# A change to a kernel

A Trainium2 kernel in Tile for eight cores. Each change is traced through the code before it is run; then its result is given, and at the end why.

## The inputs

From the reference program:

~~~python
kernel_name = 'mk_xattn_ffn_d1_seqx_r4_3e3110'
~~~

The reference program's inputs, by name, type and shape, before any split over the cores:

~~~text
x: bfloat16 [1, 2048, 256]
ctx_1024: bfloat16 [1, 1601, 256]
L0_xattn_Wq: bfloat16 [256, 256]
L0_xattn_bq: bfloat16 [256]
L0_xattn_Wk: bfloat16 [256, 256]
L0_xattn_bk: bfloat16 [256]
L0_xattn_Wv: bfloat16 [256, 256]
L0_xattn_bv: bfloat16 [256]
L0_xattn_Wo: bfloat16 [256, 256]
L0_xattn_bo: bfloat16 [256]
L0_ffn_W_in: bfloat16 [256, 1024]
L0_ffn_b_in: bfloat16 [1024]
L0_ffn_W_out: bfloat16 [1024, 256]
L0_ffn_b_out: bfloat16 [256]
~~~

## The kernel

This version passes the check below.

~~~python
import numpy as np
import ml_dtypes
from concourse import bass, bass_isa, library_config, mybir
from concourse.libnrt import PhysicalAddress
from concourse.replica_groups import get_dma_mask_from_physical, logical_to_physical_core_id
F32 = mybir.dt.float32
F32R = mybir.dt.float32r
BF = mybir.dt.bfloat16
ALU = mybir.AluOpType
ACT = mybir.ActivationFunctionType
AX = mybir.AxisListType
I16 = mybir.dt.int16
L=2048
def slot_freqs(s):
    if s:
        return [(s+128*k,kind,2.0) for k in range(16) for kind in (0,1)]
    o=[(128*k,0,1.0 if k in(0,8) else 2.0) for k in range(9)]+[(128*k,1,2.0) for k in range(1,8)]
    return o+[(64+128*k,kind,2.0) for k in range(8) for kind in (0,1)]
def make_tables():
    t1=np.arange(128); t2=np.arange(16)
    F1=np.zeros((128,128)); F1inv=np.zeros((128,128))
    for s in range(64):
        if s==0:
            F1[:,0]=1; F1[:,1]=(-1.0)**t1
            F1inv[0]=1; F1inv[1]=(-1.0)**t1
        else:
            F1[:,2*s]=np.cos(2*np.pi*s*t1/128); F1[:,2*s+1]=-np.sin(2*np.pi*s*t1/128)
            F1inv[2*s]=np.cos(2*np.pi*s*t1/128); F1inv[2*s+1]=-np.sin(2*np.pi*s*t1/128)
    G=np.zeros((8,128,2,2,128))
    TA=np.zeros((8,128,2,2,16))
    CT=np.zeros((8,128,2,2,128))
    AB=np.zeros((8,128,2,2,2,16))
    G1=np.zeros((8,128,2,2,8,8)); G2=np.zeros((8,128,2,2,8,8))
    tau1=np.arange(16); tau2=np.arange(128)
    for r in range(8):
        for g in range(2):
            for sl in range(4):
                s=8*r+4*g+sl
                for i,(f,kind,c) in enumerate(slot_freqs(s)):
                    p=32*sl+i
                    w=2*np.pi*f/L
                    for R in range(8):
                        for tp in range(2):
                            th=w*(2*R+tp)
                            k0=16*R+8*g+2*sl
                            if s==0:
                                comp=0 if f%128==0 else 1
                                G[r,k0+comp,g,tp,p]=np.cos(th) if kind==0 else -np.sin(th)
                            elif kind==0:
                                G[r,k0,g,tp,p]=np.cos(th); G[r,k0+1,g,tp,p]=np.sin(th)
                            else:
                                G[r,k0,g,tp,p]=-np.sin(th); G[r,k0+1,g,tp,p]=np.cos(th)
                    CT[r,p,g,0]=np.cos(w*tau2); CT[r,p,g,1]=np.sin(w*tau2)
                    C=np.cos(128*w*tau1); S=np.sin(128*w*tau1)
                    cc=c/L/256
                    if kind==0:
                        TA[r,p,g,0]=cc*C; TA[r,p,g,1]=-cc*S
                    else:
                        sg=1.0 if f<1024 else -1.0
                        TA[r,p,g,0]=sg*cc*S; TA[r,p,g,1]=sg*cc*C
                    AB[r,p,g,0,0]=C; AB[r,p,g,0,1]=-S
                    AB[r,p,g,1,0]=S; AB[r,p,g,1,1]=C
                    for R in range(8):
                        for lp in range(2):
                            th=w*(2*R+lp); ct,st=np.cos(th)*c/L,np.sin(th)*c/L
                            re1,re2=(ct,-st) if kind==0 else (-st,-ct)
                            im1,im2=(st,ct) if kind==0 else (ct,-st)
                            if s==0:
                                comp=0 if f%128==0 else 1
                                G1[r,p,g,lp,R,2*sl+comp]=re1; G2[r,p,g,lp,R,2*sl+comp]=re2
                            else:
                                G1[r,p,g,lp,R,2*sl]=re1; G2[r,p,g,lp,R,2*sl]=re2
                                G1[r,p,g,lp,R,2*sl+1]=im1; G2[r,p,g,lp,R,2*sl+1]=im2
    return F1,F1inv,G,TA,CT,AB,G1,G2
def r11(a):
    u = np.ascontiguousarray(np.asarray(a, np.float32)).view(np.uint32)
    u = (u + np.uint32(0x7FF) + ((u >> np.uint32(12)) & np.uint32(1))) & np.uint32(0xFFFFF000)
    return u.view(np.float32)
def input_shard_spec():
    return {
        "L0_ffn_W_in": (None, ("core_a", "core_b", "hbm")),
        "L0_ffn_W_out": (("core_a", "core_b", "hbm"), None),
    }
def kernel(tc, ins, outs):
    nc = tc.nc
    F1, F1inv, G, TA, CT, ABT, G1, G2 = make_tables()
    bf = lambda a: np.ascontiguousarray(a, dtype=np.float32).astype(ml_dtypes.bfloat16)
    c_f1 = nc.inline_tensor(r11(F1), name="c_f1")
    sel = np.tile(np.eye(16, dtype=np.float32), (8, 1))
    c_id = nc.inline_tensor(np.concatenate([np.eye(128, dtype=np.float32), sel], 1), name="c_id")
    F1invp = F1inv.reshape(8, 2, 8, 128).transpose(1, 0, 2, 3).reshape(128, 128)
    c_f1inv = nc.inline_tensor(bf(F1invp), name="c_f1inv")
    rows = np.zeros((8, 3, 128), np.float32)
    rows[0, 0] = F1[100]
    rows[:, 1:] = F1[:100].sum(0)
    rows[0, 1] += F1[100]
    c_f1r = nc.inline_tensor(r11(rows[:, 0]), name="c_f1r")
    hi = bf(rows.reshape(8, 384))
    lo = bf(rows.reshape(8, 384) - hi.astype(np.float32))
    c_row = nc.inline_tensor(np.stack([hi, lo], 1), name="c_row")
    Gv = G.reshape(8, 8, 2, 8, 2, 2, 128)
    Gn = np.stack([Gv[:, :, g, :, g] for g in range(2)], 0)
    Gn = Gn.transpose(1, 4, 2, 3, 0, 5).reshape(8, 128, 256)
    c_g = nc.inline_tensor(r11(Gn), name="c_g")
    c_pf = nc.inline_tensor(
        np.concatenate(
            [r11(CT.reshape(8, 128, 512)), TA.reshape(8, 128, 64), ABT.reshape(8, 128, 128)], 2
        ).astype(np.float32),
        name="c_pf",
    )
    WC = CT.transpose(0, 4, 2, 3, 1).reshape(8, 128, 512)
    c_pb = nc.inline_tensor(
        bf(np.concatenate([WC, G1.reshape(8, 128, 256), G2.reshape(8, 128, 256)], 2)), name="c_pb"
    )
    x, ctx, out = ins["x"], ins["ctx_1024"], outs[0]
    w = lambda n: ins["L0_xattn_" + n]
    ff = lambda n: ins["L0_ffn_" + n]
    pid = nc.sync.partition_id()
    with (
        tc.sbuf_pool(name="sb", bufs=1) as sb,
        tc.psum_pool(name="psw", bufs=1) as psw,
    ):
        T = lambda shape, dt, name: sb.tile(shape, dt, name=name)
        xt = T([128, 2, 256], BF, "xt")
        ct = T([128, 2, 256], BF, "ct")
        f1 = T([128, 128], F32R, "f1")
        g_r = T([128, 2, 128], F32R, "g_r")
        pf = T([128, 704], F32R, "pf")
        pb = T([128, 1024], BF, "pb")
        cid = T([128, 144], F32, "cid")
        f1inv = T([128, 128], BF, "f1inv")
        wq = T([128, 2, 256], BF, "wq")
        wk = T([128, 2, 256], BF, "wk")
        wv = T([128, 2, 256], BF, "wv")
        wo = T([128, 2, 256], BF, "wo")
        wi = T([128, 2, 128], BF, "wi")
        wu = T([128, 256], BF, "wu")
        f1k = T([101, 128], F32R, "f1k")
        prow = T([128, 3, 128], BF, "prow")
        brow = T([128, 3, 256], BF, "brow")
        binr = T([8, 128], BF, "binr")
        bo_b = T([128, 256], BF, "bo_b")
        bout_b = T([128, 256], BF, "bout_b")
        dk = T([128, 2, 256], F32R, "dk")
        dq = T([128, 2, 256], F32R, "dq")
        dv = T([128, 2, 258], BF, "dv")
        dw = T([128, 8, 512], BF, "dw")
        dc = T([128, 128], F32, "dc")
        da = T([128, 2, 258], BF, "da")
        dm1 = T([128, 8], F32, "dm1")
        dm2 = T([128, 8], F32, "dm2")
        do = T([128, 8, 2, 256], BF, "do")
        ident, sel16 = cid[:, 0:128], cid[:, 128:144]
        ct_r = pf[:, 0:512].rearrange("p (g x t) -> p g x t", g=2, x=2)
        ta = pf[:, 512:576].bitcast(F32).rearrange("p (g f) -> p g f", g=2)
        abt = pf[:, 576:704].bitcast(F32).rearrange("p (g a f) -> p g a f", g=2, a=2)
        wc = pb[:, 0:512].rearrange("t (g x p) -> t g x p", g=2, x=2)
        g1 = pb[:, 512:768].rearrange("p (g f) -> p g f", g=2)
        g2 = pb[:, 768:1024].rearrange("p (g f) -> p g f", g=2)
        eps = T([128, 1], F32, "eps")
        scr = T([128, 8], F32, "scr")
        orow = T([128, 128], BF, "orow")
        ones_f = T([128, 128], F32, "ones_f")
        q15 = T([128, 8], F32, "q15")
        heat = T([128, 512], BF, "heat")
        nc.vector.memset(eps[:], 1e-5)
        nc.vector.memset(heat[:], 0.0)
        nc.vector.memset(brow[:], 0.0)
        nc.vector.memset(prow[:], 0.0)
        nc.vector.memset(orow[:], 0.0)
        nc.vector.memset(orow[0:1, 0:1], 128.0)
        with tc.manual_schedule(), tc.collective(
            replica_groups=[list(range(8))],
            shared_outs=[dk[:], dq[:], dv[:], dw[:], dc[:], da[:], dm1[:], dm2[:], do[:]],
            sems=16,
        ) as cc:
            sems = iter(list(cc.sems))
            def send(dst, src, **kw):
                sem = next(sems)
                inc = cc.remote_dma_broadcast_einops(dst, src, remote_sem=sem, **kw)
                cc.wait_inc(sem, inc, acquire=[dst])
            E1 = dict(rearrange="R (S g p) c -> S (R p) g c", sizes={"g": 2, "p": 8})
            V, A, PE, PO = nc.vector, nc.scalar, nc.tensor, nc.gpsimd
            mm = PE.matmul
            def warm(n):
                for _ in range(n):
                    mm(p_heat[:], lhsT=heat[:, 0:128], rhs=heat[:], start=True, stop=True)
            dyn = lambda t: t[bass.ds(pid, 1), :, :].rearrange("o p f -> (o p) f")
            wld = lambda n: w(n).rearrange("(k p) c -> p k c", p=128)
            xv = x.rearrange("o (p s) c -> p (o s c)", s=16)
            cv = ctx[0, 0:1600, :].rearrange("(p s) c -> p (s c)", s=16)
            nc.sync.dma_start(out=xt[:].rearrange("p a c -> p (a c)"), in_=xv[:, bass.ds(pid * 512, 512)])
            nc.sync.dma_start(out=ct[0:100, :, :].rearrange("p a c -> p (a c)"), in_=cv[:, bass.ds(pid * 512, 512)])
            nc.sync.dma_start(out=f1k[100:101, :].bitcast(F32), in_=c_f1r[bass.ds(pid, 1), :])
            nc.sync.dma_start(
                out=prow[0:2, :, :].rearrange("o a f -> o (a f)"),
                in_=c_row[bass.ds(pid, 1), :, :].rearrange("o p f -> (o p) f"),
            )
            nc.sync.dma_start(out=pf[:, 0:576].bitcast(F32), in_=dyn(c_pf)[:, 0:576])
            nc.sync.dma_start(out=g_r[:].rearrange("p g f -> p (g f)").bitcast(F32), in_=dyn(c_g))
            nc.sync.dma_start(out=wv[:], in_=wld("Wv"))
            nc.sync.dma_start(out=wo[:], in_=wld("Wo"))
            nc.sync.dma_start(out=wu[:], in_=ff("W_out")[:, :])
            nc.scalar.dma_start(out=f1[:].bitcast(F32), in_=c_f1[:, :])
            nc.scalar.dma_start(out=f1k[0:100, :].bitcast(F32), in_=c_f1[0:100, :])
            nc.scalar.dma_start(out=cid[:], in_=c_id[:, :])
            nc.scalar.dma_start(out=wk[:], in_=wld("Wk"))
            nc.scalar.dma_start(out=wq[:], in_=wld("Wq"))
            PO.dma_start(out=ct[100:101, 0, :], in_=ctx[0, 1600:1601, :])
            for i, n in ((1, "bk"), (0, "bq")):
                PO.dma_start(out=brow[0:2, i, :], in_=w(n)[:].partition_broadcast(2))
            PO.dma_start(out=brow[0:2, 2, :], in_=w("bv")[:].partition_broadcast(2))
            V.memset(ones_f[:], 1.0)
            V.memset(q15[:], 1.0 / 32767.0)
            A.activation(scr[:, 0:1], eps[:], ACT.Sqrt)
            p_heat = psw.tile([128, 512], F32, name="p_heat")
            warm(10)
            st = T([128, 2, 6], F32, "st")
            mv = T([128, 2, 2], F32, "mv")
            sd = T([128, 2], F32, "sd")
            rs = T([128, 2], F32, "rs")
            h = [T([128, 256], F32R, f"h{t}") for t in range(2)]
            ctr = [T([101 - t, 256], F32R, f"ctr{t}") for t in range(2)]
            wkr = T([128, 2, 256], F32R, "wkr")
            wqr = T([128, 2, 256], F32R, "wqr")
            cfr = [T([128, 2, 128], F32R, f"cfr{t}") for t in range(2)]
            uk = [T([128, 256], F32R, f"uk{t}") for t in range(2)]
            hfr = [T([128, 2, 128], F32R, f"hfr{t}") for t in range(2)]
            uq = [T([128, 256], F32R, f"uq{t}") for t in range(2)]
            cfb = T([128, 2, 2, 128], BF, "cfb")
            gb = T([128, 2, 128], BF, "gb")
            idb = T([128, 128], BF, "idb")
            idr = T([128, 128], F32R, "idr")
            woc = T([128, 2, 258], BF, "woc")
            def root(tp):
                A.activation(sd[:, tp : tp + 1], mv[:, tp, 1:2], ACT.Sqrt, bias=eps[:], scale=1.0)
            def norm(tp):
                V.tensor_scalar(
                    out=h[tp][:], in0=xt[:, tp, :], scalar1=mv[:, tp, 0:1], scalar2=rs[:, tp : tp + 1],
                    op0=ALU.subtract, op1=ALU.mult,
                )
            PO.tensor_copy(wkr[:], wk[:])
            PO.tensor_copy(wqr[:], wq[:])
            PO.tensor_copy(idb[:], ident)
            PO.memset(woc[:, :, 256:258], 0.0)
            V.bn_stats(st[:, 0, :], xt[:, 0, :])
            V.bn_aggr(mv[:, 0, :], st[:, 0, :])
            root(0)
            A.copy(ctr[0][:], ct[0:101, 0, :])
            V.bn_stats(st[:, 1, :], xt[:, 1, :])
            V.reciprocal(rs[:, 0:1], sd[:, 0:1])
            V.bn_aggr(mv[:, 1, :], st[:, 1, :])
            root(1)
            A.copy(ctr[1][:], ct[0:100, 1, :])
            norm(0)
            V.reciprocal(rs[:, 1:2], sd[:, 1:2])
            norm(1)
            with tc.psum_pool(name="ps1", bufs=1) as ps1:
                PP = lambda shape, name: ps1.tile(shape, F32, name=name)
                p_uk = [PP([128, 256], f"p_uk{t}") for t in range(2)]
                p_uq = [PP([128, 256], f"p_uq{t}") for t in range(2)]
                p_cf = [PP([128, 2, 128], f"p_cf{t}") for t in range(2)]
                p_hf0 = PP([128, 2, 128], "p_hf0")
                p_hf = [p_hf0, p_cf[0]]
                def dft_x(tp):
                    for dh in range(2):
                        mm(
                            p_hf[tp][:, dh, :], lhsT=h[tp][:, dh * 128 : dh * 128 + 128], rhs=f1[:],
                            start=True, stop=True,
                        )
                    V.tensor_copy(hfr[tp][:], p_hf[tp][:])
                def dft_c(tp):
                    for dh in range(2):
                        mm(
                            p_cf[tp][:, dh, :], lhsT=ctr[tp][:, dh * 128 : dh * 128 + 128],
                            rhs=(f1k[:], f1[0:100, :])[tp], start=True, stop=True,
                        )
                    A.copy(cfr[tp][:], p_cf[tp][:])
                def project(p, tp, src, wr, dst, cp):
                    for dh in range(2):
                        mm(p[tp][:], lhsT=src[tp][:, dh, :], rhs=wr[:, dh, :], start=False, stop=dh == 1)
                    cp(dst[tp][:], p[tp][:])
                def sendkq(d, u, tp):
                    send(d[64 * tp : 64 * tp + 64], u[tp][:], **E1)
                def bias_q(tp):
                    mm(p_uq[tp][:], lhsT=orow[:], rhs=brow[:, 0, :], start=True, stop=False)
                def bias_k(tp):
                    mm(p_uk[tp][:], lhsT=prow[:, 1 + tp, :], rhs=brow[:, 1, :], start=True, stop=False)
                dft_c(0)
                dft_x(0)
                dft_c(1)
                bias_k(0)
                bias_k(1)
                project(p_uk, 0, cfr, wkr, uk, A.copy)
                sendkq(dk, uk, 0)
                dft_x(1)
                project(p_uk, 1, cfr, wkr, uk, A.copy)
                sendkq(dk, uk, 1)
                bias_q(0)
                bias_q(1)
                project(p_uq, 0, hfr, wqr, uq, V.tensor_copy)
                sendkq(dq, uq, 0)
                project(p_uq, 1, hfr, wqr, uq, A.copy)
                sendkq(dq, uq, 1)
                warm(1)
                for tp in range(2):
                    V.tensor_copy(cfb[:, :, tp, :], cfr[tp][:].bitcast(F32))
                PO.memset(wi[:, 0, 0:2], 0.0)
                nm = T([128, 2], F32, "nm")
                PO.memset(pf[:, 576:578].bitcast(F32), 0.0)
                PO.memset(pb[:, 0:2], 0.0)
                PO.tensor_copy(gb[:], g_r[:].bitcast(F32))
                PO.tensor_copy(idr[:], ident)
                PO.tensor_scalar(out=nm[:], in0=mv[:, :, 0], scalar1=-1.0, scalar2=None, op0=ALU.mult)
                nc.sync.dma_start(out=wi[:], in_=ff("W_in").rearrange("(k p) c -> p k c", p=128))
                nc.sync.dma_start(out=pf[:, 576:704].bitcast(F32), in_=dyn(c_pf)[:, 576:704])
                nc.sync.dma_start(out=pb[:], in_=dyn(c_pb))
                nc.sync.dma_start(out=bo_b[:], in_=w("bo")[:].partition_broadcast(128))
                nc.sync.dma_start(out=bout_b[:], in_=ff("b_out")[:].partition_broadcast(128))
                nc.sync.dma_start(out=f1inv[:], in_=c_f1inv[:, :])
                nc.sync.dma_start(out=binr[:], in_=ff("b_in").rearrange("(j p) -> j p", p=128))
            with tc.psum_pool(name="ps", bufs=1) as ps:
                def P(shape, name, dt=F32, tag="A", bufs=5):
                    return ps.tile(shape, dt, name=name, tag=tag, bufs=bufs)
                wos = T([128, 2], F32, "wos")
                wom = T([128, 2], F32, "wom")
                vfb = T([128, 2, 256], BF, "vfb")
                wsrc = T([128, 256], BF, "wsrc")
                bcol = T([128, 8], F32, "bcol")
                wmine = T([128, 512], BF, "wmine")
                am = T([128, 2], F32, "am")
                sc = T([128, 2], F32, "sc")
                isc = T([128, 2], F32, "isc")
                wtmp = T([128, 2, 256], I16, "wtmp")
                wib = T([128, 256], BF, "wib")
                def scale_w(i, src):
                    V.tensor_reduce(out=am[:, i : i + 1], in_=src, axis=AX.X, op=ALU.max, apply_absolute_value=True)
                    V.tensor_scalar(
                        out=isc[:, i : i + 1], in0=am[:, i : i + 1], scalar1=1e-8, scalar2=1.0 / 127.0,
                        op0=ALU.max, op1=ALU.mult,
                    )
                    V.reciprocal(sc[:, i : i + 1], isc[:, i : i + 1])
                def quant_w(eng, i, src, dst):
                    eng.tensor_scalar(
                        out=wtmp[:, i, :], in0=src, scalar1=sc[:, i : i + 1], scalar2=None, op0=ALU.mult
                    )
                    eng.tensor_scalar(
                        out=dst, in0=wtmp[:, i, :], scalar1=isc[:, i : i + 1], scalar2=None, op0=ALU.mult
                    )
                scale_w(1, wu[:])
                V.reduce_sum(wos[:], wo[:], axis=AX.X)
                quant_w(PO, 1, wu[:], wmine[:, 256:512])
                zk = T([128, 2, 256], F32, "zk")
                pq = T([128, 2], F32, "pq")
                junk = T([128, 2, 256], F32, "junk")
                taq = T([128, 2, 32], F32R, "taq")
                p_vf = [P([128, 256], f"p_vf{ch}") for ch in range(2)]
                def values(ch):
                    for dh in range(2):
                        mm(
                            p_vf[ch][:], lhsT=wv[:, dh, ch * 128 : ch * 128 + 128],
                            rhs=cfb[:, dh].rearrange("p t f -> p (t f)"), start=dh == 0, stop=False,
                        )
                    mm(
                        p_vf[ch][:], lhsT=brow[:, 2, ch * 128 : ch * 128 + 128],
                        rhs=prow[:, 1:3, :].rearrange("p t f -> p (t f)"), start=False, stop=True,
                    )
                values(0)
                for g in range(2):
                    p = P([128, 256], f"p_zk{g}")
                    mm(p[:], lhsT=g_r[:, g, :], rhs=dk[:, g, :], start=True, stop=True)
                    A.copy(zk[:, g, :], p[:])
                values(1)
                A.copy(vfb[:, 0, :], p_vf[0][:])
                A.copy(vfb[:, 1, :], p_vf[1][:])
                p_zq = []
                for g in range(2):
                    p = P([128, 256], f"p_zq{g}")
                    mm(p[:], lhsT=g_r[:, g, :], rhs=dq[:, g, :], start=True, stop=True)
                    p_zq.append(p)
                warm(3)
                p_c = P([16, 128], "p_c", tag="S", bufs=2)
                for g in range(2):
                    V.tensor_tensor_reduce(
                        out=junk[:, g, :], in0=p_zq[g][:], in1=zk[:, g, :], scale=1.0, scalar=0.0,
                        op0=ALU.mult, op1=ALU.add, accum_out=pq[:, g : g + 1],
                    )
                    if g == 0:
                        A.activation(taq[:, g, :], ta[:, g, :], ACT.Copy, scale=pq[:, g : g + 1])
                    else:
                        V.tensor_scalar(
                            out=taq[:, g, :], in0=ta[:, g, :], scalar1=pq[:, g : g + 1], scalar2=None, op0=ALU.mult
                        )
                    for xx in range(2):
                        mm(
                            p_c[:], lhsT=taq[:, g, xx * 16 : xx * 16 + 16], rhs=ct_r[:, g, xx, :],
                            start=g == 0 and xx == 0, stop=g == 1 and xx == 1,
                        )
                p_wt = P([128, 256], "p_wt", dt=BF, tag="S", bufs=2)
                for k in range(2):
                    PE.transpose(p_wt[:, k * 128 : k * 128 + 128], wi[:, k, :], idb[:])
                V.tensor_scalar(out=wom[:], in0=wos[:], scalar1=1.0 / 256, scalar2=None, op0=ALU.mult)
                V.tensor_scalar(out=woc[:, :, 256], in0=wos[:], scalar1=1.0 / 256, scalar2=None, op0=ALU.mult)
                V.tensor_scalar(
                    out=woc[:, 0, 0:256], in0=wo[:, 0, :], scalar1=wom[:, 0:1], scalar2=None, op0=ALU.subtract
                )
                cpart = T([16, 128], F32, "cpart")
                A.copy(cpart[:], p_c[:])
                A.copy(wsrc[:], p_wt[:])
                send(dc[:], cpart[:], repeat="R p c -> S (R p) c")
                V.tensor_scalar(
                    out=woc[:, 1, 0:256], in0=wo[:, 1, :], scalar1=wom[:, 1:2], scalar2=None, op0=ALU.subtract
                )
                uv = [T([128, 258], BF, f"uv{t}") for t in range(2)]
                for tp in range(2):
                    p_uv = P([128, 258], f"p_uv{tp}")
                    for ch in range(2):
                        mm(
                            p_uv[:], lhsT=vfb[:, ch, tp * 128 : tp * 128 + 128], rhs=woc[:, ch, :],
                            start=ch == 0, stop=ch == 1,
                        )
                    A.copy(uv[tp][:], p_uv[:])
                    send(dv[64 * tp : 64 * tp + 64], uv[tp][:], **E1)
                bom = T([128, 2], F32, "bom")
                boc = T([128, 256], F32, "boc")
                xc = T([128, 2, 258], F32R, "xc")
                A.activation(junk[:, 0, :], bo_b[:], ACT.Copy, scale=1.0 / 256, accum_out=bom[:, 0:1])
                A.mul(bom[:, 1:2], bom[:, 0:1], -1.0)
                scale_w(0, wsrc[:])
                V.tensor_scalar(out=wtmp[:, 0, :], in0=wsrc[:], scalar1=sc[:, 0:1], scalar2=None, op0=ALU.mult)
                A.activation(wib[:], wtmp[:, 0, :], ACT.Copy, scale=isc[:, 0:1])
                A.activation(boc[:], bo_b[:], ACT.Identity, bias=bom[:, 1:2], scale=1.0)
                warm(2)
                p_s = P([16, 128], "p_s", tag="S", bufs=2)
                mm(p_s[:], lhsT=sel16, rhs=dc[:], start=True, stop=True)
                m16 = T([16, 16], F32, "m16")
                wrk = T([16, 128], F32, "wrk")
                corr = T([16, 128], F32, "corr")
                mblk = T([16, 2, 16, 8], F32, "mblk")
                diag = cid[0:16, 0:16].unsqueeze(2).to_broadcast([16, 16, 8])
                warm(2)
                p_ca = P([128, 128], "p_ca")
                p_cb = P([128, 128], "p_cb")
                V.max(m16[:, 0:8], p_s[:])
                PO.tensor_tensor(
                    out=mblk[:, 0], in0=m16[:, 0:8].unsqueeze(1).to_broadcast([16, 16, 8]), in1=diag, op=ALU.mult
                )
                PO.memset(xc[:, :, 257:258].bitcast(F32), 0.0)
                PO.load_library(library_config._reserved_4)
                V.match_replace(wrk[:], m16[:, 0:8], p_s[:], -3.0e38)
                V.max(m16[:, 8:16], wrk[:])
                V.tensor_tensor(
                    out=mblk[:, 1], in0=m16[:, 8:16].unsqueeze(1).to_broadcast([16, 16, 8]), in1=diag, op=ALU.mult
                )
                A.copy(corr[:], p_s[:])
                A.activation(scr[0:16, 1:2], corr[0:16, 0:1], ACT.Exp, scale=0.0)
                zv = T([128, 2, 258], BF, "zv")
                p_zv = [P([128, 258], f"p_zv{g}") for g in range(2)]
                mm(p_ca[:], lhsT=ones_f[0:16, :], rhs=mblk[:, 0].rearrange("k a b -> k (a b)"), start=True, stop=True)
                p_ct = P([128, 16], "p_ct", tag="S", bufs=2)
                PE.transpose(p_ct[:], corr[:], ident[0:16, 0:16])
                mm(p_cb[:], lhsT=ones_f[0:16, :], rhs=mblk[:, 1].rearrange("k a b -> k (a b)"), start=True, stop=True)
                top = T([128, 16], F32, "top")
                wr2 = T([128, 256], F32, "wr2")
                nmax = T([128, 1], F32, "nmax")
                ex = T([128, 16], F32, "ex")
                V.max(top[:, 0:8], p_ca[:])
                V.match_replace(wr2[:, 0:128], top[:, 0:8], p_ca[:], -3.0e38)
                def residual(lp):
                    V.scalar_tensor_tensor(
                        out=xc[:, lp, 0:256], in0=xt[:, lp, :], scalar=nm[:, lp : lp + 1], in1=boc[:],
                        op0=ALU.add, op1=ALU.add,
                    )
                V.tensor_copy(wr2[:, 128:256], p_cb[:])
                A.mul(nmax[:], top[:, 0:1], -1.0)
                A.activation(ex[:], p_ct[:], ACT.Exp, bias=nmax[:], scale=1.0)
                p_wb = P([128, 256], "p_wb", dt=BF)
                for g in range(2):
                    mm(p_zv[g][:], lhsT=gb[:, g, :], rhs=dv[:, g, :], start=True, stop=True)
                for k in range(2):
                    PE.transpose(p_wb[:, k * 128 : k * 128 + 128], wib[:, k * 128 : k * 128 + 128], idb[:])
                p_bi = P([128, 8], "p_bi", dt=BF, tag="S", bufs=2)
                PE.transpose(p_bi[:], binr[:], idb[0:8, 0:8])
                A.copy(bcol[:], p_bi[:])
                for g in range(2):
                    A.copy(zv[:, g, :], p_zv[g][:])
                A.activation(xc[:, :, 256:257], mv[:, :, 0:1], ACT.Identity, bias=bom[:, 0:1], scale=1.0)
                A.copy(wmine[:, 0:256], p_wb[:])
                V.max(top[:, 8:16], wr2[:])
                wts = T([128, 16], BF, "wts")
                zrow = T([128, 1], F32, "zrow")
                V.scalar_tensor_tensor(
                    out=wts[:], in0=p_ct[:], scalar=top[:, 14:15], in1=ex[:], op0=ALU.is_ge, op1=ALU.mult,
                    accum_out=zrow[:],
                )
                residual(0)
                warm(2)
                p_gw = P([128, 2, 32], "p_gw", tag="S", bufs=2)
                for g in range(2):
                    for xx in range(2):
                        mm(p_gw[:, g, xx * 16 : xx * 16 + 16], lhsT=wc[:, g, xx, :], rhs=wts[:], start=True, stop=True)
                p_z = P([128, 1], "p_z", tag="S", bufs=2)
                mm(p_z[:], lhsT=ones_f[:], rhs=zrow[:], start=True, stop=True)
                warm(2)
                prod = T([128, 4, 32], F32, "prod")
                ab = T([128, 2, 2], F32, "ab")
                ltmp = T([128, 2, 128], BF, "ltmp")
                lz = T([128, 2, 128], BF, "lz")
                ag = T([128, 2, 258], BF, "ag")
                rz = T([128, 1], F32, "rz")
                def spec(g, a):
                    V.tensor_tensor_reduce(
                        out=prod[:, 2 * a + g, :], in0=p_gw[:, g, :], in1=abt[:, g, a, :], scale=1.0, scalar=0.0,
                        op0=ALU.mult, op1=ALU.add, accum_out=ab[:, g, a : a + 1],
                    )
                def lmat(g):
                    V.scalar_tensor_tensor(
                        out=lz[:, g, :], in0=g2[:, g, :], scalar=ab[:, g, 1:2], in1=ltmp[:, g, :],
                        op0=ALU.mult, op1=ALU.add,
                    )
                spec(0, 0)
                spec(1, 0)
                A.activation(ltmp[:, 1, :], g1[:, 1, :], ACT.Copy, scale=ab[:, 1, 0:1])
                spec(0, 1)
                V.tensor_scalar(out=ltmp[:, 0, :], in0=g1[:, 0, :], scalar1=ab[:, 0, 0:1], scalar2=None, op0=ALU.mult)
                spec(1, 1)
                lmat(0)
                lmat(1)
                residual(1)
                for g in range(2):
                    p_ag = P([128, 258], f"p_ag{g}")
                    mm(p_ag[:], lhsT=lz[:, g, :], rhs=zv[:, g, :], start=True, stop=True)
                    if g == 1:
                        V.tensor_copy(ag[:, g, :], p_ag[:])
                    else:
                        A.copy(ag[:, g, :], p_ag[:])
                    send(
                        da[64 * g : 64 * g + 64], ag[:, g, :], rearrange="R (l S p) c -> S (R p) l c",
                        sizes={"l": 2, "p": 8},
                    )
                send(dw[:], wmine[:], repeat="R p c -> S p R c")
                A.activation(scr[:, 2:3], ag[:, 0, 0:1], ACT.Sqrt, scale=0.0)
                p_x2 = [P([128, 258], f"p_x2{lp}") for lp in range(2)]
                p_x2b = [P([128, 256], f"p_x2b{lp}", tag="S", bufs=2) for lp in range(2)]
                for lp in range(2):
                    mm(p_x2[lp][:], lhsT=idr[:], rhs=xc[:, lp, :], start=True, stop=False)
                    mm(p_x2b[lp][:], lhsT=idr[:], rhs=xc[:, lp, 0:256], start=True, stop=False)
                warm(1)
                f1z = T([128, 128], BF, "f1z")
                V.reciprocal(rz[:], p_z[:])
                V.tensor_scalar(out=f1z[:], in0=f1inv[:], scalar1=rz[:], scalar2=None, op0=ALU.mult)
                ss = T([128, 2], F32, "ss")
                amx = T([128, 2], F32, "amx")
                for lp in range(2):
                    mm(p_x2[lp][:], lhsT=f1z[:], rhs=da[:, lp, :], start=False, stop=True)
                    mm(p_x2b[lp][:], lhsT=f1z[:], rhs=da[:, lp, 0:256], start=False, stop=True)
                for lp in range(2):
                    A.activation(junk[:, lp, :], p_x2[lp][:, 0:256], ACT.Square, accum_out=ss[:, lp : lp + 1])
                    V.tensor_reduce(
                        out=amx[:, lp : lp + 1], in_=p_x2b[lp][:], axis=AX.X, op=ALU.max, apply_absolute_value=True
                    )
                warm(6)
                sd2 = T([128, 2], F32, "sd2")
                r2 = T([128, 2], F32, "r2")
                A.activation(sd2[:], ss[:], ACT.Sqrt, bias=eps[:], scale=1.0 / 256)
                A.activation(scr[:, 3:4], sd2[:, 0:1], ACT.Gelu, scale=0.0)
                rx = T([128, 2], F32, "rx")
                V.reciprocal(rx[:], amx[:])
                am1 = T([128, 1], F32, "am1")
                V.tensor_tensor_reduce(
                    out=scr[:, 4:6], in0=sd2[:], in1=rx[:], scale=-32767.0, scalar=-32767.0 * 1e8, op0=ALU.mult,
                    op1=ALU.max, accum_out=am1[:],
                )
                V.reciprocal(r2[:], sd2[:])
                def amax_send(am, dm, name):
                    every = T([128, 1], F32, name + "e")
                    PO.partition_all_reduce(every[:], am[:], channels=128, reduce_op=bass_isa.ReduceOp.max)
                    send(dm[:], every[:], repeat="R p c -> S p (R c)")
                def amax_get(dm, name):
                    s = T([128, 1], F32, name + "s")
                    inv = T([128, 1], F32, name + "inv")
                    V.reduce_max(inv[:], dm[:], axis=AX.X)
                    V.reciprocal(s[:], inv[:])
                    return s, inv
                h2 = T([128, 2, 256], F32, "h2")
                def scale_h2(lp):
                    V.tensor_scalar(
                        out=h2[:, lp, :], in0=p_x2[lp][:, 0:256], scalar1=r2[:, lp : lp + 1], scalar2=None, op0=ALU.mult
                    )
                amax_send(am1, dm1, "m1")
                scale_h2(0)
                scale_h2(1)
                p_ht = [P([128, 256], f"p_ht{ch}") for ch in range(2)]
                for lp in range(2):
                    for ch in range(2):
                        PE.transpose(p_ht[ch][:, lp * 128 : lp * 128 + 128], h2[:, lp, ch * 128 : ch * 128 + 128], ident)
                inv1, s1 = amax_get(dm1, "m1")
                warm(3)
                htmp = T([128, 2, 256], I16, "htmp")
                hq = T([128, 2, 256], BF, "hq")
                V.tensor_scalar(out=htmp[:, 0, :], in0=p_ht[0][:], scalar1=s1[:], scalar2=None, op0=ALU.mult)
                A.activation(htmp[:, 1, :], p_ht[1][:], ACT.Copy, scale=s1[:])
                V.tensor_scalar(out=hq[:, 0, :], in0=htmp[:, 0, :], scalar1=inv1[:], scalar2=None, op0=ALU.mult)
                V.tensor_scalar(
                    out=hq[:, 1, 0:128], in0=htmp[:, 1, 0:128], scalar1=inv1[:], scalar2=None, op0=ALU.mult
                )
                A.activation(hq[:, 1, 128:256], htmp[:, 1, 128:256], ACT.Copy, scale=inv1[:])
                hid = T([128, 8, 256], BF, "hid")
                am2 = T([128, 8], F32, "am2")
                for jt in range(8):
                    p_h = P([128, 256], f"p_h{jt}")
                    for ch in range(2):
                        mm(
                            p_h[:], lhsT=dw[:, jt, ch * 128 : ch * 128 + 128], rhs=hq[:, ch, :],
                            start=ch == 0, stop=ch == 1,
                        )
                    A.activation(hid[:, jt, :], p_h[:], ACT.Gelu, bias=bcol[:, jt : jt + 1], scale=1.0)
                    V.tensor_reduce(
                        out=am2[:, jt : jt + 1], in_=hid[:, jt, :], axis=AX.X, op=ALU.max,
                        apply_absolute_value=True,
                    )
                warm(4)
                am2m = T([128, 1], F32, "am2m")
                V.tensor_tensor_reduce(
                    out=junk[:, 0, 0:8], in0=am2[:], in1=q15[:], scale=1.0, scalar=1e-8 / 32767, op0=ALU.mult,
                    op1=ALU.max, accum_out=am2m[:],
                )
                amax_send(am2m, dm2, "m2")
                xb2 = T([128, 2, 256], F32, "xb2")
                x2m = T([128, 2], F32, "x2m")
                for lp in range(2):
                    V.tensor_copy(x2m[:, lp : lp + 1], p_x2[lp][:, 256:257])
                    V.scalar_tensor_tensor(
                        out=xb2[:, lp, :], in0=p_x2[lp][:, 0:256], scalar=x2m[:, lp : lp + 1], in1=bout_b[:],
                        op0=ALU.add, op1=ALU.add,
                    )
                warm(3)
                s2, inv2 = amax_get(dm2, "m2")
                warm(2)
                hdq = T([128, 8, 2, 128], BF, "hdq")
                hdt = T([128, 8, 2, 128], I16, "hdt")
                hidv = hid[:].rearrange("p j (l t) -> p j l t", l=2)
                p_o = [P([128, 256], f"p_o{lp}") for lp in range(2)]
                def round_v(lp, a, b):
                    V.tensor_scalar(
                        out=hdt[:, a:b, lp, :], in0=hidv[:, a:b, lp, :], scalar1=s2[:], scalar2=None, op0=ALU.mult
                    )
                def cast_v(lp, a, b):
                    V.tensor_copy(hdq[:, a:b, lp, :], hdt[:, a:b, lp, :])
                def ffn2(lp, order):
                    for n, jt in enumerate(order):
                        mm(p_o[lp][:], lhsT=hdq[:, jt, lp, :], rhs=dw[:, jt, 256:512], start=n == 0, stop=n == 7)
                def finish(lp):
                    V.scalar_tensor_tensor(
                        out=do[:, 0, lp, :], in0=p_o[lp][:], scalar=inv2[:], in1=xb2[:, lp, :],
                        op0=ALU.mult, op1=ALU.add,
                    )
                def quant_a(lp, a, b):
                    A.activation(hdt[:, a:b, lp, :], hidv[:, a:b, lp, :], ACT.Copy, scale=s2[:])
                    A.copy(hdq[:, a:b, lp, :], hdt[:, a:b, lp, :])
                quant_a(0, 6, 8)
                quant_a(1, 4, 8)
                round_v(0, 0, 1)
                round_v(0, 1, 3)
                cast_v(0, 0, 1)
                cast_v(0, 1, 3)
                round_v(0, 3, 6)
                round_v(1, 0, 4)
                cast_v(0, 3, 6)
                cast_v(1, 0, 4)
                ffn2(0, (0, 1, 2, 6, 7, 3, 4, 5))
                ffn2(1, range(8))
                ov = out.rearrange("o (p r l) c -> (o p) r l c", r=8, l=2)
                for lp in range(2):
                    finish(lp)
                arrived = [[next(sems) for lp in range(2)] for far in range(2)]
                for arm in tc.SwitchCoreId([mybir.EngineType.Pool, mybir.EngineType.SP], n=128):
                    node = arm.node_id_4
                    me = arm.logical % 8
                    phys = lambda r: logical_to_physical_core_id(arm.logical - me + r, node)
                    masks = [get_dma_mask_from_physical(phys(r), phys(0)) for r in range(1, 8)]
                    peer = PhysicalAddress.from_phys(phys(0), node_id=node)
                    if me:
                        for lp in range(2):
                            cc.remote_dma(
                                do[:, me, lp, :], do[:, 0, lp, :], remote_sem=arrived[me // 4][lp], pid=peer.pnc,
                                routing_id=peer.rid, dma_engine_mask=masks[me - 1],
                            )
                    else:
                        for lp in range(2):
                            nc.sync.dma_start(out=ov[:, 0, lp, :], in_=do[:, 0, lp, :])
                        for lp in range(2):
                            for far in range(2):
                                lo, hi = max(4 * far, 1), 4 * far + 4
                                total = sum(bin(masks[r - 1]).count("1") for r in range(lo, hi))
                                cc.wait_inc(arrived[far][lp], total, acquire=[do[:, lo:hi, lp, :]])
                        for far, lp in ((0, 0), (1, 0), (0, 1), (1, 1)):
                            rs_ = slice(max(4 * far, 1), 4 * far + 4)
                            nc.sync.dma_start(out=ov[:, rs_, lp, :], in_=do[:, rs_, lp, :])
~~~

## The check

Each version is built for the chip and then run in the instruction-level simulator with its race detector on. The run must end, and the outputs must be finite and agree with the reference within bounds. A version can fail by a data race, a semaphore race, a deadlock, NaN or inf, wrong values, a read of memory that it has not written, or a refusal by the build. The simulator fills memory that was never written with NaN and refuses most reads of bytes that still belong to an earlier tile. Tile gives a tile its slot at its first write; tiles of one tag take their slots in the order in which the code first writes them, while other ready work may be reordered; a deadlock over slots is found when the kernel is built.

## Change 1, to the kernel above

~~~diff
--- before.py
+++ after.py
@@ -89,12 +89,13 @@
     sel = np.tile(np.eye(16, dtype=np.float32), (8, 1))
     c_id = nc.inline_tensor(np.concatenate([np.eye(128, dtype=np.float32), sel], 1), name="c_id")
     F1invp = F1inv.reshape(8, 2, 8, 128).transpose(1, 0, 2, 3).reshape(128, 128)
-    c_f1inv = nc.inline_tensor(bf(F1invp), name="c_f1inv")
     rows = np.zeros((8, 3, 128), np.float32)
     rows[0, 0] = F1[100]
     rows[:, 1:] = F1[:100].sum(0)
     rows[0, 1] += F1[100]
-    c_f1r = nc.inline_tensor(r11(rows[:, 0]), name="c_f1r")
+    c_f1k = nc.inline_tensor(
+        r11(np.concatenate([np.tile(F1[:100], (8, 1, 1)), rows[:, :1]], 1)), name="c_f1k"
+    )
     hi = bf(rows.reshape(8, 384))
     lo = bf(rows.reshape(8, 384) - hi.astype(np.float32))
     c_row = nc.inline_tensor(np.stack([hi, lo], 1), name="c_row")
@@ -104,13 +105,21 @@
     c_g = nc.inline_tensor(r11(Gn), name="c_g")
     c_pf = nc.inline_tensor(
         np.concatenate(
-            [r11(CT.reshape(8, 128, 512)), TA.reshape(8, 128, 64), ABT.reshape(8, 128, 128)], 2
+            [r11(CT.reshape(8, 128, 512)), TA.reshape(8, 128, 64)], 2
         ).astype(np.float32),
         name="c_pf",
     )
     WC = CT.transpose(0, 4, 2, 3, 1).reshape(8, 128, 512)
+    abt_bits = np.ascontiguousarray(ABT.reshape(8, 128, 128), dtype=np.float32).view(ml_dtypes.bfloat16)
     c_pb = nc.inline_tensor(
-        bf(np.concatenate([WC, G1.reshape(8, 128, 256), G2.reshape(8, 128, 256)], 2)), name="c_pb"
+        np.concatenate(
+            [
+                bf(np.concatenate([WC, G1.reshape(8, 128, 256), G2.reshape(8, 128, 256)], 2)),
+                np.tile(bf(F1invp), (8, 1, 1)), abt_bits,
+            ],
+            2,
+        ),
+        name="c_pb",
     )
     x, ctx, out = ins["x"], ins["ctx_1024"], outs[0]
     w = lambda n: ins["L0_xattn_" + n]
@@ -125,10 +134,9 @@
         ct = T([128, 2, 256], BF, "ct")
         f1 = T([128, 128], F32R, "f1")
         g_r = T([128, 2, 128], F32R, "g_r")
-        pf = T([128, 704], F32R, "pf")
-        pb = T([128, 1024], BF, "pb")
+        pf = T([128, 576], F32R, "pf")
+        pb = T([128, 1408], BF, "pb")
         cid = T([128, 144], F32, "cid")
-        f1inv = T([128, 128], BF, "f1inv")
         wq = T([128, 2, 256], BF, "wq")
         wk = T([128, 2, 256], BF, "wk")
         wv = T([128, 2, 256], BF, "wv")
@@ -153,7 +161,8 @@
         ident, sel16 = cid[:, 0:128], cid[:, 128:144]
         ct_r = pf[:, 0:512].rearrange("p (g x t) -> p g x t", g=2, x=2)
         ta = pf[:, 512:576].bitcast(F32).rearrange("p (g f) -> p g f", g=2)
-        abt = pf[:, 576:704].bitcast(F32).rearrange("p (g a f) -> p g a f", g=2, a=2)
+        f1inv = pb[:, 1024:1152]
+        abt = pb[:, 1152:1408].bitcast(F32).rearrange("p (g a f) -> p g a f", g=2, a=2)
         wc = pb[:, 0:512].rearrange("t (g x p) -> t g x p", g=2, x=2)
         g1 = pb[:, 512:768].rearrange("p (g f) -> p g f", g=2)
         g2 = pb[:, 768:1024].rearrange("p (g f) -> p g f", g=2)
@@ -172,13 +181,16 @@
         with tc.manual_schedule(), tc.collective(
             replica_groups=[list(range(8))],
             shared_outs=[dk[:], dq[:], dv[:], dw[:], dc[:], da[:], dm1[:], dm2[:], do[:]],
-            sems=16,
+            sems=12,
         ) as cc:
             sems = iter(list(cc.sems))
-            def send(dst, src, **kw):
-                sem = next(sems)
-                inc = cc.remote_dma_broadcast_einops(dst, src, remote_sem=sem, **kw)
-                cc.wait_inc(sem, inc, acquire=[dst])
+            sent = []
+            def send(dst, src, more=False, **kw):
+                sem = sent[0][0] if sent else next(sems)
+                sent.append((sem, cc.remote_dma_broadcast_einops(dst, src, remote_sem=sem, **kw), dst))
+                if not more:
+                    cc.wait_inc(sem, sum(s[1] for s in sent), acquire=[s[2] for s in sent])
+                    sent.clear()
             E1 = dict(rearrange="R (S g p) c -> S (R p) g c", sizes={"g": 2, "p": 8})
             V, A, PE, PO = nc.vector, nc.scalar, nc.tensor, nc.gpsimd
             mm = PE.matmul
@@ -191,18 +203,17 @@
             cv = ctx[0, 0:1600, :].rearrange("(p s) c -> p (s c)", s=16)
             nc.sync.dma_start(out=xt[:].rearrange("p a c -> p (a c)"), in_=xv[:, bass.ds(pid * 512, 512)])
             nc.sync.dma_start(out=ct[0:100, :, :].rearrange("p a c -> p (a c)"), in_=cv[:, bass.ds(pid * 512, 512)])
-            nc.sync.dma_start(out=f1k[100:101, :].bitcast(F32), in_=c_f1r[bass.ds(pid, 1), :])
+            nc.sync.dma_start(out=f1k[:].bitcast(F32), in_=dyn(c_f1k))
             nc.sync.dma_start(
                 out=prow[0:2, :, :].rearrange("o a f -> o (a f)"),
                 in_=c_row[bass.ds(pid, 1), :, :].rearrange("o p f -> (o p) f"),
             )
-            nc.sync.dma_start(out=pf[:, 0:576].bitcast(F32), in_=dyn(c_pf)[:, 0:576])
+            nc.sync.dma_start(out=pf[:].bitcast(F32), in_=dyn(c_pf))
             nc.sync.dma_start(out=g_r[:].rearrange("p g f -> p (g f)").bitcast(F32), in_=dyn(c_g))
             nc.sync.dma_start(out=wv[:], in_=wld("Wv"))
             nc.sync.dma_start(out=wo[:], in_=wld("Wo"))
             nc.sync.dma_start(out=wu[:], in_=ff("W_out")[:, :])
             nc.scalar.dma_start(out=f1[:].bitcast(F32), in_=c_f1[:, :])
-            nc.scalar.dma_start(out=f1k[0:100, :].bitcast(F32), in_=c_f1[0:100, :])
             nc.scalar.dma_start(out=cid[:], in_=c_id[:, :])
             nc.scalar.dma_start(out=wk[:], in_=wld("Wk"))
             nc.scalar.dma_start(out=wq[:], in_=wld("Wq"))
@@ -281,7 +292,7 @@
                         mm(p[tp][:], lhsT=src[tp][:, dh, :], rhs=wr[:, dh, :], start=False, stop=dh == 1)
                     cp(dst[tp][:], p[tp][:])
                 def sendkq(d, u, tp):
-                    send(d[64 * tp : 64 * tp + 64], u[tp][:], **E1)
+                    send(d[64 * tp : 64 * tp + 64], u[tp][:], more=tp == 0, **E1)
                 def bias_q(tp):
                     mm(p_uq[tp][:], lhsT=orow[:], rhs=brow[:, 0, :], start=True, stop=False)
                 def bias_k(tp):
@@ -307,17 +318,14 @@
                     V.tensor_copy(cfb[:, :, tp, :], cfr[tp][:].bitcast(F32))
                 PO.memset(wi[:, 0, 0:2], 0.0)
                 nm = T([128, 2], F32, "nm")
-                PO.memset(pf[:, 576:578].bitcast(F32), 0.0)
                 PO.memset(pb[:, 0:2], 0.0)
                 PO.tensor_copy(gb[:], g_r[:].bitcast(F32))
                 PO.tensor_copy(idr[:], ident)
                 PO.tensor_scalar(out=nm[:], in0=mv[:, :, 0], scalar1=-1.0, scalar2=None, op0=ALU.mult)
                 nc.sync.dma_start(out=wi[:], in_=ff("W_in").rearrange("(k p) c -> p k c", p=128))
-                nc.sync.dma_start(out=pf[:, 576:704].bitcast(F32), in_=dyn(c_pf)[:, 576:704])
                 nc.sync.dma_start(out=pb[:], in_=dyn(c_pb))
                 nc.sync.dma_start(out=bo_b[:], in_=w("bo")[:].partition_broadcast(128))
                 nc.sync.dma_start(out=bout_b[:], in_=ff("b_out")[:].partition_broadcast(128))
-                nc.sync.dma_start(out=f1inv[:], in_=c_f1inv[:, :])
                 nc.sync.dma_start(out=binr[:], in_=ff("b_in").rearrange("(j p) -> j p", p=128))
             with tc.psum_pool(name="ps", bufs=1) as ps:
                 def P(shape, name, dt=F32, tag="A", bufs=5):
@@ -420,7 +428,7 @@
                             start=ch == 0, stop=ch == 1,
                         )
                     A.copy(uv[tp][:], p_uv[:])
-                    send(dv[64 * tp : 64 * tp + 64], uv[tp][:], **E1)
+                    send(dv[64 * tp : 64 * tp + 64], uv[tp][:], more=tp == 0, **E1)
                 bom = T([128, 2], F32, "bom")
                 boc = T([128, 256], F32, "boc")
                 xc = T([128, 2, 258], F32R, "xc")
@@ -472,7 +480,7 @@
                         op0=ALU.add, op1=ALU.add,
                     )
                 V.tensor_copy(wr2[:, 128:256], p_cb[:])
-                A.mul(nmax[:], top[:, 0:1], -1.0)
+                V.tensor_scalar(out=nmax[:], in0=top[:, 0:1], scalar1=-1.0, scalar2=None, op0=ALU.mult)
                 A.activation(ex[:], p_ct[:], ACT.Exp, bias=nmax[:], scale=1.0)
                 p_wb = P([128, 256], "p_wb", dt=BF)
                 for g in range(2):
@@ -530,13 +538,10 @@
                 for g in range(2):
                     p_ag = P([128, 258], f"p_ag{g}")
                     mm(p_ag[:], lhsT=lz[:, g, :], rhs=zv[:, g, :], start=True, stop=True)
-                    if g == 1:
-                        V.tensor_copy(ag[:, g, :], p_ag[:])
-                    else:
-                        A.copy(ag[:, g, :], p_ag[:])
+                    A.copy(ag[:, g, :], p_ag[:])
                     send(
                         da[64 * g : 64 * g + 64], ag[:, g, :], rearrange="R (l S p) c -> S (R p) l c",
-                        sizes={"l": 2, "p": 8},
+                        sizes={"l": 2, "p": 8}, more=g == 0,
                     )
                 send(dw[:], wmine[:], repeat="R p c -> S p R c")
                 A.activation(scr[:, 2:3], ag[:, 0, 0:1], ACT.Sqrt, scale=0.0)
@@ -548,7 +553,7 @@
                 warm(1)
                 f1z = T([128, 128], BF, "f1z")
                 V.reciprocal(rz[:], p_z[:])
-                V.tensor_scalar(out=f1z[:], in0=f1inv[:], scalar1=rz[:], scalar2=None, op0=ALU.mult)
+                V.tensor_scalar(out=f1z[:], in0=f1inv, scalar1=rz[:], scalar2=None, op0=ALU.mult)
                 ss = T([128, 2], F32, "ss")
                 amx = T([128, 2], F32, "amx")
                 for lp in range(2):
~~~

### Trace

1. The diff in order.
 - Constants: `c_f1inv` and `c_f1r` go, `c_f1k` comes. `c_pf` loses ABT. `c_pb` gains F1invp and `abt_bits`.
 - Tiles: `pf` goes 704→576, `pb` 1024→1408, and `f1inv` is dropped as a tile.
 - Views: `f1inv` and `abt` become slices of `pb`.
 - Collective: `sems` goes 16→12, and `send` gains `more` and the list `sent`.
 - Loads: `f1k` in one DMA, `pf` in one DMA; the late `pf` and `f1inv` loads and the `pf` memset go.
 - `sendkq`, the `dv` loop and the `da` loop pass `more` on their first half.
 - `nmax` moves from ScalarE to VectorE, and the copy of `p_ag1` from VectorE to ScalarE.
 - `f1z` reads `f1inv` as a view.

2. `c_f1k` shape. `np.tile(F1[:100], (8, 1, 1))` gives (8,100,128), and `rows[:, :1]` is (8,1,128). Joined on axis 1 they give (8,101,128). `r11` rounds each element as before. Row 100 for core 0 is `F1[100]`; for cores 1 to 7 it is zero, because only `rows[0, 0]` was set in that plane. `dyn(c_f1k)` is [101,128] and `f1k` is [101,128], so all 101 partitions have a writer. `dft_c(0)` reads `f1k[:]` against `ctr[0]` of 101 partitions. The removed two DMAs wrote the same 100+1 rows. 101 is prime, so by the Trainium skill's DMA page all descriptors may sit on one engine; about a hundred is far below 65,535. Same values, one writer.

3. `pf`. `c_pf` is now 512+64 = 576 columns and `pf[:]` is 576, so shapes match. `ct_r` reads 0:512 and `ta` reads 512:576. Does anything still name 576:704? `abt` was the only user and it moved; the memset of 576:578 left with its DMA. Closed.

4. `pb`. Columns: 512+256+256 = 1024, then 128 of F1invp, then `abt_bits`. ABT is (8,128,2,2,2,16) reshaped to (8,128,128), made float32 and viewed as bfloat16, which gives (8,128,256). The total is 1408, equal to the tile. `f1inv = pb[:, 1024:1152]` holds the 128 columns, and `abt = pb[:, 1152:1408].bitcast(F32)` holds 128 floats. Its byte offset in the tile is 1152×2 = 2304, a multiple of 4, as the element alignment rule asks. The order inside ABT (g, a, f=2×16=32) matches `rearrange("p (g a f) -> p g a f", g=2, a=2)`, 2·2·32 = 128. Space: pf −512 bytes, pb +768, f1inv −256; net zero.

5. Could the float bits be damaged by travelling as bfloat16? Both ends, `c_pb` and `pb`, are BF, so the DMA has no cast and issues from sync, the hardware path. `np.concatenate` joins arrays of one dtype, so bits are copied. A low half whose bits 7 to 14 are all ones would read as bf16 NaN or infinity. The main cosines are 0.70710678 (low half 04F3), 0.92387953 (835E), 0.38268343 (EF15), 1 and 0: none has that pattern. Entries that should be zero are residues near 1e-16 with arbitrary mantissas, about one in 256 of which may have it. No compute instruction reads columns 1152:1408 as bfloat16: `spec` reads `abt[:, g, a, :]` as F32, `wc`, `g1`, `g2` end at 1024, and `f1inv` ends at 1152. What remains is whether the simulator examines a plain copy's payload for NaN; the printed lines do not show that. It stays as a residual risk.

6. Order of the `pb` writes. `PO.memset(pb[:, 0:2], 0.0)` comes first, then `nc.sync.dma_start(out=pb[:], in_=dyn(c_pb))` rewrites the whole tile. Tile tracks this overlap. Readers `wc`, `abt`, `g1`, `g2` and `f1z` all come later in the code and overlap the DMA's bytes. Both new views are slices of the tile itself, so the dependence follows the access. `f1z` also keeps `rz` as its scalar. Nothing reads `f1inv` before that DMA in the code.

7. Semaphore count. Taken in order: dk 1, dq 1, dc 1, dv 1, da 1, dw 1, dm1 1, dm2 1 = 8, then `arrived` takes 2×2 = 4. The total is 12, equal to `sems=12`. The old count was 2+2+1+2+2+1+1+1+4 = 16, which agrees with the old constant.

8. The `sent` list by hand. dk tp=0: `sent` is empty, `next(sems)` gives s0, a triple is appended, `more=True`, no wait. Then `dft_x(1)` and `project` run with no send. dk tp=1: `sem = sent[0][0]` is s0, appended, `wait_inc(s0, inc0+inc1, acquire=[dk[0:64], dk[64:128]])`, cleared. dq does the same with s1, before `warm(1)`. dc finds the list empty, takes s2 and waits at once. dv takes s3 for both halves, da takes s4, dw takes s5 after da cleared. Does another send fall between two halves and steal the semaphore? The `dv` and `da` loops contain only their own sends. `more` is a named parameter, so it does not leak into `**kw`.

9. Can a wait on a shared semaphore pass early? The Trainium skill warns that two DMAs in flight on one semaphore can fill an intermediate count, with a chunk stale. Here the only wait is for the sum of both increments, and no other increment targets that semaphore. The sum is reached only when every engine of every sender of both halves has posted. A fast peer's second half can arrive before a slow peer's first, but the total still lacks the slow part. The intermediate value is never awaited, so the warning does not bite, and no wait has two alternative sets of increments.

10. Does any reader use the first half before the joint wait? `dk[:, g, :]`, `dq[:, g, :]`, `dv[:, g, :]` and `da[:, lp, :]` span all 128 partitions and are read after the second send. Both halves are in `acquire`. The first half's source (`uk[0]`, `uq[0]`, `uv[0]`, `ag[:, 0]`) is written once, so deferring the wait exposes no overwrite.

11. Could the deferred wait hang? The second send on each core needs `uk[1]`, `uq[1]`, `uv[1]` or `ag[:, 1]`. Their producers read local data: `cfr`, `hfr`, `vfb`, `lz`, `zv`. None depends on the first half of the same exchange having been acquired. Every core sends both halves, so the sum arrives.

12. `nmax` on VectorE: `top` in SBUF, immediate scalar, [128,1] F32 output; legal. It follows `wr2[:, 128:256]` from `p_cb`, whose matmul needs `mblk` and, in PE order, the transpose of `corr`. `corr` comes from ScalarE before `ex`. `ex` then waits on VectorE for `nmax`. VectorE does not wait on `ex` until `wts`, later in the code. No cycle.

13. `A.copy(ag[:, g, :], p_ag[:])` for g=1: PSUM fp32 read, bf16 SBUF write, legal on ScalarE. It waits on the `p_ag1` matmul, which needs `lz` from VectorE and `zv` copied earlier. The following ScalarE `Sqrt` reads `ag[:, 0, 0:1]`, already written. `p_x2` and `p_x2b` allocations keep their order, and the slot of `p_ag1` is freed by that one copy.

14. Weighing. No count, shape, order or legality fault remains. The riskiest new access is `abt` read as float through a bf16 tile; it closes by the aligned `bitcast(F32)` and the cast-free DMA. The only open point is a NaN test on copied bf16 payloads. Next is the shared semaphore, closed by `sum(s[1] for s in sent)`. The forecast is a pass.

Verdict before the run: it passes the check (chance of passing: 80 in 100).

### Result

The version produced NaN or inf.

~~~text
concourse.bass_interp.WorkerFailure: Worker process crashed during simulation: 4 (exit code 1), 5 (exit code 1), 6 (exit code 1)
Worker 4 raised bass_rust.NonfiniteError: c_pb has 32 nan elements, 0.01775568181818182%
(The other workers' errors are in this exception's `raised`, and on stderr.)
~~~

## Trying a fix

Step 5's open point is the fault: 32 of the 128×1408 elements in one core's `c_pb` block (0.0177557%) read as bf16 NaN, which points to low halves in `abt_bits`. Storing and copying the same bits as float32 pairs keeps every exponent field a finite one.

~~~diff
--- before.py
+++ after.py
@@ -119,5 +119,5 @@
             ],
             2,
-        ),
+        ).view(np.float32),
         name="c_pb",
     )
@@ -324,5 +324,5 @@
                 PO.tensor_scalar(out=nm[:], in0=mv[:, :, 0], scalar1=-1.0, scalar2=None, op0=ALU.mult)
                 nc.sync.dma_start(out=wi[:], in_=ff("W_in").rearrange("(k p) c -> p k c", p=128))
-                nc.sync.dma_start(out=pb[:], in_=dyn(c_pb))
+                nc.sync.dma_start(out=pb[:].bitcast(F32), in_=dyn(c_pb))
                 nc.sync.dma_start(out=bo_b[:], in_=w("bo")[:].partition_broadcast(128))
                 nc.sync.dma_start(out=bout_b[:], in_=ff("b_out")[:].partition_broadcast(128))
~~~

Each float32 word takes its exponent from a finite bf16 table entry or from ABT's own finite float, so no NaN remains. Both sides are [128,704] float32, with no cast and all 2816 bytes per partition covered. A paired word may be subnormal, harmless if the copy keeps bits. The joint waits have not been proved by the stopped run, but their counts close. A pass is likely. Chance of passing: 88 in 100.

The patched version passed the check.

The pass confirms that the copy is accepted once both sides are accessed as float32, and that no second fault stopped the run; the patched version was not run on a chip. The patch only quiets the check: the same bytes reach `pb`, and `abt` reads the same floats. It gives up no overlap and no part of the change. Neither hunk was run alone.

## Why change 1 failed

The rule that decides the case is the check's: by its message and the pass, a plain copy's source is judged in the dtype of the view through which the copy reads it, even where no instruction computes on it so. Before the change ABT lay in `c_pf`, declared float32, and `c_pb` held only finite values that `bf` had rounded.

On a chip the copy moves bytes unchanged and `abt` is read only as F32, so only the checker objects.

The trace in hindsight. Step 5 met the fault and closed on too little: it left as "a residual risk" whether a copy's payload is examined. The check's list of failures names "NaN or inf" without limiting it to the outputs. ABT has 16,384 low halves per core, but only the residues at the zeros have arbitrary ones. On each of cores 3 to 5 there are 3,584 such entries, many of them copies of one another, and one in 256 of them is about 14, so hits were to be expected. Step 14 then weighed a pass above this likely event.

Step 5's list of five magnitudes is complete: `w=2*np.pi*f/L` gives `C=np.cos(128*w*tau1)` an angle of 2π·f·tau1/16, a multiple of π/8 for every whole f. The NaN halves therefore come from the residues at the zeros, and their low halves were never computed. Step 5's size for them, near 1e-16, is too small for many: the angles pass 10,000, so rounding leaves up to about 1e-12, which makes the low halves no less arbitrary.

Step 11 holds, since it denies only a dependence on the first half of the same exchange; it leaves unsaid that `lz` and `zv` are computed from data of the earlier `dc` and `dv` exchanges. Steps 7 to 10 recount correctly, and the patched version keeps the shared semaphores.

To carry over. When float32 bits are packed into a constant or tile that is read as bfloat16, test every 16-bit half for the NaN or infinity pattern, because this simulator judges a copy's source by the dtype of the view that reads it even where the kernel only copies it; carrying the pack as float32 needs the same test on the paired values.
